# Filler matmuls on idle PSUM banks and wider router products in the TensorE schedule of a fused attention and MoE layer

A Trainium2 kernel in raw Bass, reviewed for correctness before it was run.

## The reference

~~~python
import numpy as np
import jax
import jax.numpy as jnp
def _softmax(x, axis=-1):
    return jax.nn.softmax(x, axis=axis)
def _gelu(x):
    return jax.nn.gelu(x, approximate=True)
def _silu(x):
    return jax.nn.silu(x)
def _sigmoid(x):
    return jax.nn.sigmoid(x)
def _layernorm(x, axis=-1, eps=1e-05):
    m = jnp.mean(x, axis=axis, keepdims=True)
    v = jnp.var(x, axis=axis, keepdims=True)
    return (x - m) / jnp.sqrt(v + eps)
def _scatter_add(tgt, idx, src, axis=0):
    return tgt.at[idx].add(src)
def _segment_sum(src, seg, n):
    return jax.ops.segment_sum(src, seg, n)
kernel_name = 'mk_seq_preln_d1_jaxref_r8_724a04'
def setup_inputs(seed: int=0):
    np.random.seed(seed)
    _w = jnp.asarray
    def _L0_attn_setup():
        import jax, jax.numpy as jnp
        import numpy as np
        B, S, D, H = (4, 1024, 128, 16)
        HD = D // H
        def elu_feature_map(x):
            return jax.nn.elu(x) + 1.0
        key = jax.random.key(seed)
        k1, k2, k3 = jax.random.split(key, 3)
        x = jax.random.normal(k1, (B, S, D), dtype=jnp.float32)
        w_qkv = jax.random.normal(k2, (3 * D, D), dtype=jnp.float32) * D ** (-0.5)
        w_out = jax.random.normal(k3, (D, D), dtype=jnp.float32) * D ** (-0.5)
        return {'x': x, 'w_qkv': w_qkv, 'w_out': w_out}
    _L0_attn_in = _L0_attn_setup()
    def _L0_ffn_setup():
        import jax, jax.numpy as jnp
        import numpy as np
        import math
        B, S, H, I, E = (4, 256, 128, 512, 8)
        TOP_K = 2
        CAPACITY_FACTOR = 1.25
        key = jax.random.key(seed)
        k1, k2, k3, k4, k5 = jax.random.split(key, 5)
        x = jax.random.normal(k1, (B, S, H), dtype=jnp.float32)
        W_router = jax.random.normal(k2, (E, H), dtype=jnp.float32) * (1.0 / math.sqrt(H))
        b_router = jnp.zeros((E,), dtype=jnp.float32)
        experts_inter = jax.random.normal(k3, (E, H, I), dtype=jnp.float32) * 0.02
        experts_out = jax.random.normal(k4, (E, I, H), dtype=jnp.float32) * 0.02
        return {'x': x, 'W_router': W_router, 'b_router': b_router, 'experts_inter': experts_inter, 'experts_out': experts_out}
    _L0_ffn_in = _L0_ffn_setup()
    _d = {'L0_attn_x': _L0_attn_in['x'], 'L0_attn_w_qkv': _L0_attn_in['w_qkv'], 'L0_attn_w_out': _L0_attn_in['w_out'], 'L0_ffn_W_router': _L0_ffn_in['W_router'], 'L0_ffn_b_router': _L0_ffn_in['b_router'], 'L0_ffn_experts_inter': _L0_ffn_in['experts_inter'], 'L0_ffn_experts_out': _L0_ffn_in['experts_out']}
    _x0 = _d['L0_attn_x']
    _d['L0_attn_x'] = jax.random.normal(jax.random.fold_in(jax.random.key(seed), 1), (8, 1024, 128), dtype=_x0.dtype)
    del _x0
    return _d
def reference(L0_attn_x, L0_attn_w_qkv, L0_attn_w_out, L0_ffn_W_router, L0_ffn_b_router, L0_ffn_experts_inter, L0_ffn_experts_out):
    def _L0_attn_ref(x, w_qkv, w_out):
        import jax, jax.numpy as jnp
        import numpy as np
        B, S, D, H = (4, 1024, 128, 16)
        HD = D // H
        def elu_feature_map(x):
            return jax.nn.elu(x) + 1.0
        Bv, Sv, Dv = x.shape
        qkv = (x @ w_qkv.T).reshape(Bv, Sv, 3, H, HD)
        qkv = jnp.transpose(qkv, (2, 0, 3, 1, 4))
        q, k, v = (qkv[0], qkv[1], qkv[2])
        q = elu_feature_map(q)
        k = elu_feature_map(k)
        kv = jnp.einsum('bhsd,bhse->bhde', k, v)
        out = jnp.einsum('bhsd,bhde->bhse', q, kv)
        k_sum = k.sum(axis=2)
        normalizer = jnp.einsum('bhsd,bhd->bhs', q, k_sum)[..., None]
        normalizer = jnp.maximum(normalizer, 1e-06)
        out = (out / normalizer).transpose(0, 2, 1, 3).reshape(Bv, Sv, Dv)
        return out @ w_out.T
    def _L0_ffn_ref(x, W_router, b_router, experts_inter, experts_out):
        import jax, jax.numpy as jnp
        import numpy as np
        import math
        B, S, H, I, E = (4, 256, 128, 512, 8)
        TOP_K = 2
        CAPACITY_FACTOR = 1.25
        b, s, h = x.shape
        e = experts_inter.shape[0]
        T = b * s
        capacity = math.ceil(T / e * CAPACITY_FACTOR)
        x_flat = x.reshape(T, h)
        logits = x_flat @ W_router.T + b_router
        weights_flat = jax.nn.softmax(logits, axis=-1)
        top_vals, top_idx = jax.lax.top_k(weights_flat, TOP_K)
        topk_flat = jnp.zeros_like(weights_flat).at[jnp.arange(T)[:, None], top_idx].set(top_vals)
        routing_mask = (topk_flat > 0).astype(jnp.int32)
        order = jnp.argsort(-routing_mask, axis=0, stable=True)
        sorted_mask = jnp.take_along_axis(routing_mask, order, axis=0)
        sorted_mask = sorted_mask[:capacity]
        sorted_idx = order[:capacity]
        used_tokens = (sorted_idx * sorted_mask).reshape(-1)
        mask_flat = sorted_mask.reshape(-1).astype(x.dtype)
        inputs_tokens = x_flat[used_tokens] * mask_flat[:, None]
        inputs_tokens = inputs_tokens.reshape(capacity, e, h)
        inputs_weights = jnp.take_along_axis(topk_flat, sorted_idx, axis=0)
        hmid = jnp.einsum('ceh,ehi->cei', inputs_tokens, experts_inter)
        hmid = jax.nn.relu(hmid)
        out = jnp.einsum('cei,eih->ceh', hmid, experts_out)
        out = out * inputs_weights[:, :, None]
        combined = jnp.zeros((T, h), dtype=x.dtype).at[used_tokens].add(out.reshape(-1, h))
        return combined.reshape(b, s, h)
    x = L0_attn_x
    x = x + _L0_attn_ref(_layernorm(x, axis=-1), L0_attn_w_qkv, L0_attn_w_out)
    x = x + _L0_ffn_ref(_layernorm(x, axis=-1), L0_ffn_W_router, L0_ffn_b_router, L0_ffn_experts_inter, L0_ffn_experts_out)
    return x
_drawn_inputs = setup_inputs
def setup_inputs(seed=0):
    import zlib
    import numpy as np
    out = dict(_drawn_inputs(seed))
    spreads = {'L0_ffn_b_router': (0.0, 0.8)}
    factors = {'L0_ffn_experts_inter': 2.682}
    for name, (base, spread) in spreads.items():
        noise = np.random.default_rng([zlib.crc32(name.encode()), seed]).standard_normal(out[name].shape)
        drawn = base * np.exp(spread * noise) if base else spread * noise
        out[name] = jnp.asarray(drawn.astype(out[name].dtype))
    for name, factor in factors.items():
        out[name] = (out[name] * factor).astype(out[name].dtype)
    return out
~~~

## The kernel before

This version passed the check below.

Parts that the change does not touch are left out, as marked.

~~~python
from contextlib import ExitStack
import concourse.bass as bass
from concourse import mybir
F32 = mybir.dt.float32
F32R = mybir.dt.float32r
BF16 = mybir.dt.bfloat16
I32 = mybir.dt.int32
U32 = mybir.dt.uint32
ALU = mybir.AluOpType
ACT = mybir.ActivationFunctionType
AX = mybir.AxisListType
P = 128
HEADS = 16
TOP = 2
LN_EPS = 1e-5
NORM_MIN = 1e-6
ON_QUEUE = 16
HEAD_WARM = (14, 8)
FAR = 16384.0
class Seq:
    def __init__(self, n, parity, half):
        self.n, self.u, self.half = n, parity, half
    @staticmethod
    def fixed(n):
        return Seq(n, n % 2, n // 2)
    def shift(self, k):
        if isinstance(self.n, int):
            return Seq.fixed(self.n + k)
        v = self.u + k
        return Seq(self.n + k, v % 2, self.half + v // 2)
def wait(eng, sem, value, most=None):
    if isinstance(value, int):
        if most is not None:
            value = min(value, most)
        if value <= 0:
            return
    eng.wait_ge(sem, value)
class Chain:
    def __init__(self, eng, sem, per, first=0):
        self.eng, self.sem, self.per, self.first = eng, sem, per, first
    def begin(self, b):
        self.base, self.j = (b.n - self.first) * self.per, 0
    def tick(self, ins):
        self.j += 1
        assert self.j <= self.per
        ins.then_inc(self.sem, 1)
        return self.j
    def after(self, j):
        self.eng.wait_ge(self.sem, self.base + j)
    def link(self, ins):
        self.after(self.tick(ins))
    def end(self):
        assert self.j == self.per, (self.j, self.per)
def moe_layer(nc, x, w_qkv, w_out, w_router, b_router, w_inter, w_exp_out, out):
    NB, S, D = x.shape
    E, _, I = w_inter.shape
    TILES = S // P
    CH = 2
    TC = TILES // CH
    HD = D // HEADS
    CAP = -(-NB * S * 5 // (E * 4))
    ET = CAP // P
    PAIR = 2
    NCH = ET // PAIR
    IB = I // P
    PAY = D + 2 * E
    ROWS = NB * S * TOP
    ON = D + HEADS
    AHEAD = 2
    CHUNKS = E * NCH
    KEPT = 16
    EARLY = 4
    assert D == P and CAP % P == 0 and ET % PAIR == 0 and TC * P == 512
    x_v = x.rearrange("b (p t) d -> b p t d", p=P)
    out_v = out.rearrange("b (p t) d -> b p t d", p=P)
    shares = nc.dram_tensor("shares", [ROWS, D], F32).ap()
    shares_v = shares.rearrange("(b p t) d -> b p (t d)", b=NB, p=P)
    places = nc.dram_tensor("places", [E * CAP, PAY], F32).ap()
    blank_v = places.rearrange("(e p t) c -> e p (t c)", e=E, p=P)
    places_v = places.rearrange("(e m p t) c -> e m p (t c)", e=E, m=NCH, p=P)
    w2_v = w_exp_out.rearrange("e (c p) h -> e p c h", p=P)
    with ExitStack() as ctx:
        def sb(name, shape, dt=F32):
            return ctx.enter_context(nc.sbuf_tensor(name, shape, dt))
        def sem(name):
            return ctx.enter_context(nc.semaphore(name))
        bank = [ctx.enter_context(nc.psum_tensor(f"bank{i}", [P, 512], F32)) for i in range(8)]
        ident = sb("ident", [P, P])
        ident_bf = sb("ident_bf", [P, P], BF16)
        before = sb("before", [P, P], BF16)
        ones_bf = sb("ones_bf", [P, P], BF16)
        head_mask = sb("head_mask", [P, HEADS, HD])
        head_sel = sb("head_sel", [P, HEADS])
        number_e = sb("number_e", [P, TILES, E])
        base_e = sb("base_e", [P, TILES, E])
        bias_e = sb("bias_e", [P, E])
        w_t = sb("w_t", [P, 4, P])
        wr_t = sb("wr_t", [P, E])
        minus_one = sb("minus_one", [P, 1])
        pair_id = sb("pair_id", [P, NB, TILES])
        xs = sb("xs", [P, NB, TILES, PAY])
        stats = sb("stats", [P, AHEAD + NB, 2 * TILES, 6])
        ln = sb("ln", [P, 2, 10, 2 * TILES])
        g_sb = sb("g_sb", [P, D + 1])
        gt_sb = sb("gt_sb", [P, D])
        kvn = sb("kvn", [P, ON])
        nrm = sb("nrm", [P, CH, TC * HEADS])
        rnrm = sb("rnrm", [P, CH, TC * HEADS])
        logit = sb("logit", [P, TILES, E])
        top_val = sb("top_val", [P, TILES, 8])
        top_idx = sb("top_idx", [P, TILES, 8], U32)
        expo = sb("expo", [P, TILES, E])
        total = sb("total", [P, 3, TILES])
        chosen = sb("chosen", [P, TOP, TILES, E])
        either = sb("either", [P, TILES, E])
        taken = sb("taken", [P, E])
        base_m = sb("base_m", [P, TILES, E])
        over = sb("over", [P, TILES, E])
        place = sb("place", [P, TILES, E])
        place_k = sb("place_k", [P, TOP, TILES, E])
        mask_bf = sb("mask_bf", [P, TILES, E], BF16)
        seen = sb("seen", [P, NB + 1, E], BF16)
        choice = sb("choice", [P, TOP, TILES])
        spot = sb("spot", [P, NB, TOP, TILES], I32)
        limit = sb("limit", [P, NCH])
        needs = sb("needs", [P, NCH, E], I32)
        ends = sb("ends", [P, NB - 1], I32)
        rows = sb("rows", [P, E, PAIR, PAY])
        w2 = sb("w2", [P, 2, IB, D])
        row_tokens = sb("row_tokens", [P, KEPT, PAIR], I32)
        with nc.sbuf_tensor("pair_late", [P, NB - EARLY, TILES, TOP, D], F32) as pair_late:
            pass
        w1_hl = [sb(f"w1_{h}", [P, E, I], F32R) for h in ("hi", "lo")]
        w2_hl = [sb(f"w2_{h}", [P, E, IB, D], F32R) for h in ("hi", "lo")]
        with nc.sbuf_tensor("x1t", [P, CH, 512], F32) as x1t:
            pass
        rt_hl = [sb(f"rt_{h}", [P, 2, PAIR * P], F32R) for h in ("hi", "lo")]
        with nc.sbuf_tensor("w_raw", [P, 4, P], F32) as w_raw:
            pass
        with nc.sbuf_tensor("short", [P, NCH, E, NB - 1], F32) as short, \
                nc.sbuf_tensor("late", [P, NCH, E], F32) as late, \
                nc.sbuf_tensor("not_full", [P, NB - 1, E], F32) as not_full, \
                nc.sbuf_tensor("last_chunk", [P, NB - 1, E], F32) as last_chunk, \
                nc.sbuf_tensor("last_of", [P, NB - 1], F32) as last_of:
            pass
        yt = sb("yt", [P, 2, PAIR * P])
        with nc.sbuf_tensor("w1", [P, E, I], F32) as w1:
            pass
        hid_hl = [sb(f"hid_{h}", [P, 2, IB, PAIR * P], F32R) for h in ("hi", "lo")]
        with nc.sbuf_tensor("empty", [P, ET, PAY], F32) as empty, \
                nc.sbuf_tensor("zeros", [P, TILES * TOP * D], F32) as zeros, \
                nc.sbuf_tensor("wr_raw", [E, P], F32) as wr_raw, \
                nc.sbuf_tensor("wr_raw_t", [P, E], F32) as wr_raw_t, \
                nc.sbuf_tensor("ones_f", [P, P], F32) as ones_f, \
                nc.sbuf_tensor("centre", [P, P], F32) as centre:
            pass
        yo = sb("yo", [P, KEPT, PAIR, D])
        with nc.sbuf_tensor("pair_early", [P, EARLY, TILES, TOP, D], F32) as pair_early:
# ... lines 159 to 213 left out
        pair_summed, out_ready, out_stored = sem("pair_summed"), sem("out_ready"), sem("out_stored")
        b_t0, b_t1, b_k, b_q, b_g, b_o0, b_o1, b_y = bank
        o_bank = [b_o0, b_o1]
        def k_bank(s, c):
            return b_o0 if c == 1 and isinstance(s.n, int) and s.n == 0 else b_k
        b_t = [b_t0, b_t1]
        GT0, KV0 = 160, 320
        POS0 = TILES * E
# ... lines 222 to 254 left out
        def _(sp):
# ... lines 256 to 261 left out
            sp.dma_start(wr_raw[:], w_router).then_inc(w_in, ON_QUEUE)
            sp.dma_start(bias_e[:], b_router.rearrange("(a e) -> a e", a=1).to_broadcast([P, E])).then_inc(wr_in, ON_QUEUE)
            load_x(Seq.fixed(1))
            with sp.Fori(1, NB // 2) as i:
# ... lines 266 to 302 left out
        def _(pool):
# ... lines 304 to 324 left out
            g.iota(number_e[:], pattern=[[0, TILES], [1, E]], base=0, channel_multiplier=0,
                   allow_small_or_imprecise_dtypes=True).then_inc(const_done, 1)
            g.iota(base_e[:], pattern=[[0, TILES], [CAP, E]], base=int(FAR), channel_multiplier=0,
                   allow_small_or_imprecise_dtypes=True).then_inc(const_done, 1)
            g.iota(pair_id[:], pattern=[[TOP * S, NB], [TOP, TILES]], base=0, channel_multiplier=TOP * TILES,
                   allow_small_or_imprecise_dtypes=True).then_inc(payload_ids, 1)
            g.iota(limit[:], pattern=[[PAIR * P, NCH]], base=PAIR * P, channel_multiplier=0,
                   allow_small_or_imprecise_dtypes=True).then_inc(limits_set, 1)
            def arrived(b):
                pool.wait_ge(sent[b], TILES * TOP * ON_QUEUE)
# ... lines 335 to 406 left out
        def _(pe):
            mm, turn = nc.tensor.matmul, nc.tensor.transpose
            pe.wait_ge(const_done, 8)
            pe.wait_ge(w_in, 3 * ON_QUEUE)
            for c in range(4):
                turn(b_t0[:, c * P:(c + 1) * P], w_raw[:, c, :], ident[:])
            turn(b_t1[:, 0:E], wr_raw[:], ident[0:E, 0:E]).then_inc(w_turned, 1)
            def plus_one(b_out):
                mm(b_out[:].rearrange("p (k n) -> p k n", n=P), ones_bf[0:1, :],
                   ones_bf[0:1, :].rearrange("p (a n) -> p a n", a=1).to_broadcast([1, TC, P]), start=True, stop=False)
            def turn_x(s, c):
                pe.wait_ge(xn_ready, s.n * CH + (c + 1))
                wait(pe, x1t_ready[c], s.n - 1)
                for k in range(TC):
                    ins = turn(b_t[c][:, k * P:(k + 1) * P], xn[:, s.u, c * TC + k, 0:D], ident[:])
                ins.then_inc(x_turned[c], 1)
            def make_k(s, c):
                pe.wait_ge(xt_ready[c], s.n + 1)
                b = k_bank(s, c)
                if b is b_k:
                    wait(pe, phik_ready, s.n * CH + c)
                plus_one(b)
                for k in range(TC):
                    ins = mm(b[:, k * P:(k + 1) * P], xt[:, c, k * P:(k + 1) * P], w_t[:, 1, :],
                             start=False, stop=(k == TC - 1))
                ins.then_inc(k_made, 1)
            def make_q(s, c):
                pe.wait_ge(xt_ready[c], s.n + 1)
                wait(pe, phiq_ready, s.n * CH + c)
                plus_one(b_q)
                mm(b_q[:], w_t[:, 0, :], xt[:, c, :], start=False, stop=True).then_inc(q_made, 1)
            def make_g(s, c):
                pe.wait_ge(phik_ready, s.n * CH + (c + 1))
                if c == 0:
                    wait(pe, kvn_ready, s.n)
                for k in range(TC):
                    ins = mm(b_g[:, 0:D + 1], phik[:, c, k * P:(k + 1) * P], xn[:, s.u, c * TC + k, :],
                             start=(c == 0 and k == 0), stop=(c == 1 and k == TC - 1))
                ins.then_inc(g_made if c else g_half, 1)
            def turn_g(s):
                pe.wait_ge(g_kept, s.n + 1)
                turn(b_g[:, GT0:GT0 + P], g_sb[:, 0:D], ident[:]).then_inc(g_turned, 1)
            def make_kv(s):
                pe.wait_ge(gt_kept, s.n + 1)
                mm(b_g[:, KV0:KV0 + P], gt_sb[:], w_t[:, 2, :], start=True, stop=True).then_inc(kv_made, 1)
            def make_o(s, c):
                if c == 0:
                    pe.wait_ge(kvn_ready, s.n + 1)
                pe.wait_ge(phiq_ready, s.n * CH + (c + 1))
                wait(pe, o_ready, s.n * CH + c)
                for k in range(TC):
                    ins = mm(o_bank[k // 2][:, (k % 2) * 256:(k % 2) * 256 + ON],
                             phiqt[:, s.u, c, k * P:(k + 1) * P], kvn[:], start=True, stop=True)
                ins.then_inc(o_made, 1)
            def turn_o(s, c):
                pe.wait_ge(o_ready, s.n * CH + (c + 1))
                wait(pe, xt_ready[c], s.n + 2, NB)
                wait(pe, x1t_ready[c], s.n)
                for k in range(TC):
                    ins = turn(b_t[c][:, k * P:(k + 1) * P], on[:, c, k * P:(k + 1) * P], ident[:])
                ins.then_inc(o_turned[c], 1)
            def make_y(s, c):
                pe.wait_ge(ot_ready[c], s.n + 1)
                if c == 0:
                    wait(pe, places_read, s.n)
                else:
                    pe.wait_ge(x1_ready, s.n * CH + 1)
                for k in range(TC):
                    ins = mm(b_y[:, k * P:(k + 1) * P], ot[:, c, k * P:(k + 1) * P], w_t[:, 3, :],
                             start=True, stop=True)
                ins.then_inc(y_made, 1)
            def turn_x1(s, c):
                pe.wait_ge(x1_ready, s.n * CH + (c + 1))
                wait(pe, ot_ready[c], s.n + 1)
                for k in range(TC):
                    ins = turn(b_t[c][:, k * P:(k + 1) * P], xs[:, s.n, c * TC + k, 0:D], ident[:])
                ins.then_inc(x1_turned[c], 1)
            def route(s, c):
                pe.wait_ge(x1t_ready[c], s.n + 1)
                if c == 0:
                    pe.wait_ge(x1_ready, s.n * CH + CH)
                    pe.wait_ge(wr_centred, 1)
                for k in range(TC):
                    j = c * TC + k
                    ins = mm(b_y[:, j * E:(j + 1) * E], x1t[:, c, k * P:(k + 1) * P], wr_t[:],
                             start=True, stop=True)
                if c == 1:
                    ins.then_inc(logits_made, 1)
            def positions(s):
                pe.wait_ge(mask_ready, s.n + 1)
                pos = b_y[:, POS0:2 * POS0].rearrange("p (t e) -> p t e", e=E)
                mm(pos, ones_bf[:], seen[:, s.n:s.n + 1, :].to_broadcast([P, TILES, E]),
                   start=True, stop=False)
                for j in range(TILES):
                    m = mask_bf[:, j:j + 1, :]
                    if j < TILES - 1:
                        mm(pos[:, j + 1:, :], ident_bf[:], m.to_broadcast([P, TILES - 1 - j, E]),
                           start=False, stop=False)
                    ins = mm(pos, before[:], m.to_broadcast([P, TILES, E]), start=False, stop=(j == TILES - 1))
                ins.then_inc(pos_made, 1)
            def centre_w1(e):
                if e == 0:
                    pe.wait_ge(w1_in, E * ON_QUEUE)
                    pe.wait_ge(centre_set, 1)
                    pe.wait_ge(phik_ready, NB * CH)
                elif e == 1:
                    pe.wait_ge(phiq_ready, NB * CH)
                wait(pe, w1_lo_ready, e - 1)
                mm(w1_bank(e)[:], centre[:], w1[:, e, :], start=True, stop=True).then_inc(w1_centred, 1)
            def count():
                pe.wait_ge(spots_ready, NB - 1)
                mm(b_g[:, 0:(NB - 1) * E], ones_bf[:], seen[:, 1:NB, :].rearrange("p b e -> p (b e)"),
                   start=True, stop=True).then_inc(counts_made, 1)
            def head():
                a, b = Seq.fixed(0), Seq.fixed(1)
                turn_x(a, 0)
                turn_x(a, 1)
                make_k(a, 0)
                make_k(a, 1)
                make_q(a, 0)
                make_g(a, 0)
                make_q(a, 1)
                make_g(a, 1)
                turn_x(b, 0)
                turn_g(a)
                turn_x(b, 1)
                make_kv(a)
                make_o(a, 0)
                make_k(b, 0)
                make_o(a, 1)
                turn_o(a, 0)
                make_y(a, 0)
                make_k(b, 1)
                turn_o(a, 1)
                make_y(a, 1)
                turn_x1(a, 0)
                make_q(b, 0)
                turn_x1(a, 1)
                route(a, 0)
                route(a, 1)
                make_g(b, 0)
                make_q(b, 1)
                make_g(b, 1)
                positions(a)
            def step(do, t):
                if t == NB + 1:
                    count()
                do(turn_g, 1)
                do(turn_x1, 2, 1, first=1)
                do(route, 2, 0, first=1)
                if t == NB + 1:
                    centre_w1(7)
                do(make_kv, 1)
                do(route, 2, 1, first=1)
                do(make_o, 1, 0)
                if t == NB:
                    centre_w1(0)
                do(turn_x, 0, 0)
                do(make_k, 0, 0)
                do(make_o, 1, 1)
                if t == NB:
                    centre_w1(1)
                do(turn_x, 0, 1)
                do(turn_o, 1, 0)
                do(positions, 2, first=1)
                if t == NB:
                    centre_w1(2)
                    centre_w1(3)
                do(make_q, 0, 0)
                do(make_k, 0, 1)
                do(make_y, 1, 0)
                do(turn_o, 1, 1)
                if t == NB:
                    centre_w1(4)
                do(make_g, 0, 0)
                do(make_y, 1, 1)
                if t == NB:
                    centre_w1(5)
                do(make_q, 0, 1)
                do(make_g, 0, 1)
                do(turn_x1, 1, 0)
                if t == NB:
                    centre_w1(6)
            for k in range(HEAD_WARM[0]):
                turn(b_o1[:, 0:P], ident[:], ident[:])
            pe.wait_ge(w_kept, 1)
            mm(b_y[:, 0:E], ones_f[:], wr_raw_t[:], start=True, stop=True).then_inc(wr_summed, 1)
            for k in range(HEAD_WARM[1]):
                turn(b_o1[:, 0:P], ident[:], ident[:])
            head()
            run(pe, step, 2, NB + 1, (NB + 2, NB + 2))
            def products(out, weights, moving):
                terms = [(w[a], x[b]) for w, x in zip(weights, moving) for a, b in ((0, 0), (0, 1), (1, 0))]
                for j, (w, x) in enumerate(terms):
                    ins = mm(out, w, x, start=(j == 0), stop=(j == len(terms) - 1))
                return ins
            def turn_rows(c):
                e, v = c % E, c % 2
                pe.wait_ge(rows_in[e], (c // E + 1) * ON_QUEUE)
                wait(pe, rt_lo_ready, c - 1)
                for k in range(PAIR):
                    ins = turn(bank[v][:, k * P:(k + 1) * P], rows[:, e, k, 0:D], ident[:])
                ins.then_inc(r_turned, 1)
            def hidden(c):
                e, v = c % E, c % 2
                if c == 0:
                    pe.wait_ge(w1_lo_ready, E)
                if c == 1:
                    pe.wait_ge(needs_set, 1)
                pe.wait_ge(rt_lo_ready, c + 1)
                for i in range(IB):
                    ins = products(bank[2 + 2 * v + i // 2][:, (i % 2) * 256:(i % 2) * 256 + PAIR * P],
                                   [[w[:, e, i * P:(i + 1) * P] for w in w1_hl]], [[r[:, v, :] for r in rt_hl]])
                    if i % 2:
                        ins.then_inc(h_made, 1)
            def expert_out(c):
                e, v = c % E, c % 2
                if c == 0:
                    pe.wait_ge(w2_lo_ready, E)
                if c == 1:
                    pe.wait_ge(places_read, NB)
                pe.wait_ge(h_lo_ready, c * 2 + 2)
                wait(pe, yo_ready, c - 1)
                products(bank[6 + v][:, 0:PAIR * P],
                         [[w[:, e, i, :] for w in w2_hl] for i in range(IB)],
                         [[h[:, v, i, :] for h in hid_hl] for i in range(IB)]).then_inc(e_made, 1)
            def turn_y(c):
                v = c % 2
                pe.wait_ge(yt_ready, c + 1)
                for k in range(PAIR):
                    ins = turn(bank[6 + v][:, 256 + k * P:256 + (k + 1) * P], yt[:, v, k * P:(k + 1) * P], ident[:])
                ins.then_inc(y_turned, 1)
            walk(turn_rows, hidden, expert_out, turn_y)
        @block.scalar
        def _(act):
            f = nc.scalar.activation
            def first_norm(s, c):
                if c == 0:
                    act.wait_ge(ln_ready, s.n + 1)
                    wait(act, g_made, s.n - 1)
                elif isinstance(s.n, int) and s.n == 0:
                    act.wait_ge(half_normed, 1)
                    act.sem_inc(xn_ready, 1)
                    return
                for j in range(c * TC, (c + 1) * TC):
                    ins = f(xn[:, s.u, j, 0:D], xs[:, s.n, j, 0:D], ACT.Identity,
                            bias=ln[:, s.u, 9, TILES + j:TILES + j + 1], scale=ln[:, s.u, 8, TILES + j:TILES + j + 1])
                ins.then_inc(xn_ready, 1)
            def keep_xt(s, c):
                act.wait_ge(x_turned[c], s.n + 1)
                wait(act, q_made, (s.n - 1) * CH + (c + 1))
                nc.scalar.copy(xt[:, c, :], b_t[c][:]).then_inc(xt_ready[c], 1)
            def exp_k(s, c):
                act.wait_ge(k_made, s.n * CH + (c + 1))
                wait(act, phik_ready, (s.n - 1) * CH + (c + 1))
                f(kx[:, c, :], k_bank(s, c)[:], ACT.Exp, bias=minus_one[:]).then_inc(k_exp, 1)
            def exp_q(s, c):
                act.wait_ge(q_made, s.n * CH + (c + 1))
                wait(act, phiq_ready, (s.n - 1) * CH + (c + 1))
                f(qx[:, c, :], b_q[:], ACT.Exp, bias=minus_one[:]).then_inc(q_exp, 1)
            def keep_g(s):
                act.wait_ge(g_made, s.n + 1)
                wait(act, kvn_ready, s.n)
                nc.scalar.copy(g_sb[:], b_g[:, 0:D + 1]).then_inc(g_kept, 1)
            def keep_gt(s):
                act.wait_ge(g_turned, s.n + 1)
                nc.scalar.copy(gt_sb[:], b_g[:, GT0:GT0 + P]).then_inc(gt_kept, 1)
            def keep_ot(s, c):
                act.wait_ge(o_turned[c], s.n + 1)
                wait(act, y_made, (s.n - 1) * CH + (c + 1))
                nc.scalar.copy(ot[:, c, :], b_t[c][:]).then_inc(ot_ready[c], 1)
            def rough_root(s):
# ... lines 679 to 682 left out
            def keep_x1t(s, c):
                act.wait_ge(x1_turned[c], s.n + 1)
                wait(act, logits_made, s.n)
                nc.scalar.copy(x1t[:, c, :], b_t[c][:]).then_inc(x1t_ready[c], 1)
            def exp_logits(s):
                wait(act, mask_ready, s.n)
# ... lines 689 to 788 left out
        def _(dve):
# ... lines 790 to 831 left out
                ch.link(v.scalar_tensor_tensor(out=r[:, 8, :], in0=r[:, 7, :], scalar=1.5, in1=r[:, 6, :],
                                               op0=ALU.add, op1=ALU.mult))
                ch.end()
                v.scalar_tensor_tensor(out=r[:, 9, :], in0=r[:, 0, :], scalar=-0.5, in1=r[:, 8, :],
                                       op0=ALU.mult, op1=ALU.mult).then_inc(ln_ready, 1)
            def phi_k(s, c):
                dve.wait_ge(k_exp, s.n * CH + (c + 1))
                wait(dve, g_made if c else g_half, s.n)
                v.scalar_tensor_tensor(out=phik[:, c, :], in0=k_bank(s, c)[:], scalar=1.0, in1=kx[:, c, :],
                                       op0=ALU.max, op1=ALU.min).then_inc(phik_ready, 1)
            def phi_q(s, c):
                dve.wait_ge(q_exp, s.n * CH + (c + 1))
                wait(dve, o_made, (s.n - 1) * CH)
                v.scalar_tensor_tensor(out=phiqt[:, s.u, c, :], in0=b_q[:], scalar=1.0, in1=qx[:, c, :],
                                       op0=ALU.max, op1=ALU.min).then_inc(phiq_ready, 1)
            def mask_kv(s):
                dve.wait_ge(kv_made, s.n + 1)
                wait(dve, o_made, s.n * CH)
                v.tensor_tensor(kvn[:, 0:D], b_g[:, KV0:KV0 + P], head_mask[:].rearrange("p h j -> p (h j)"),
                                ALU.mult)
                v.tensor_scalar(kvn[:, D:ON], head_sel[:], g_sb[:, D:D + 1], None, ALU.mult).then_inc(kvn_ready, 1)
            def normalise_o(s, c):
                dve.wait_ge(o_made, s.n * CH + (c + 1))
                wait(dve, o_turned[c], s.n)
                ch = o_links
                if c == 0:
                    ch.begin(s)
                else:
                    ch.base, ch.j = s.n * ch.per, ch.per // 2
                def heads(h):
                    return slice(h * 2 * HEADS, (h + 1) * 2 * HEADS)
                floored = [ch.tick(v.tensor_scalar(
                    nrm[:, c, heads(h)].rearrange("p (k n) -> p k n", k=2),
                    o_bank[h][:].rearrange("p (k n) -> p k n", n=256)[:, :, D:ON], NORM_MIN, None, ALU.max))
                    for h in range(2)]
                inverse = []
                for h in range(2):
                    ch.after(floored[h])
                    inverse.append(ch.tick(v.reciprocal(rnrm[:, c, heads(h)], nrm[:, c, heads(h)])))
                for h in range(2):
                    ch.after(inverse[h])
                    src = o_bank[h][:].rearrange("p (k n) -> p k n", n=256)[:, :, 0:D]
                    r = rnrm[:, c, heads(h)].rearrange("p (k h a) -> p k h a", k=2, a=1)
                    ins = v.tensor_tensor(
                        on[:, c, h * 256:(h + 1) * 256].rearrange("p (k h j) -> p k h j", k=2, j=HD),
                        src.rearrange("p k (h j) -> p k h j", j=HD), r.to_broadcast([P, 2, HEADS, HD]), ALU.mult)
                ins.then_inc(o_ready, 1)
            def residual(s, c):
                dve.wait_ge(y_made, s.n * CH + (c + 1))
                half = xs[:, s.n, c * TC:(c + 1) * TC, 0:D]
                v.tensor_tensor(half, b_y[:].rearrange("p (t d) -> p t d", d=D), half, ALU.add).then_inc(x1_ready, 1)
                dve.wait_ge(x1_ready, s.n * CH + (c + 1))
                for k in range(TC):
                    ins = v.bn_stats(stats[:, s.n + AHEAD, c * TC + k, :], half[:, k, :])
                if c == CH - 1:
                    ins.then_inc(stats2_ready, 1)
            def bcast_e(m):
                return m[:].rearrange("p (a e) -> p a e", a=1).to_broadcast([P, TILES, E])
            def wide(m):
                return m.rearrange("p (t a) -> p t a", a=1).to_broadcast([P, TILES, E])
            def choose(s):
                dve.wait_ge(logits_made, s.n + 1)
                dve.wait_ge(ln_ready, s.n + (AHEAD + 1))
                ch = choose_links
                ch.begin(s)
                v.tensor_tensor(logit[:], b_y[:, 0:TILES * E].rearrange("p (t e) -> p t e", e=E),
                                wide(ln[:, s.u, 8, 0:TILES]), ALU.mult).then_inc(logits_kept, 1)
                dve.wait_ge(logits_kept, s.n + 1)
                ch.link(v.tensor_tensor(logit[:], logit[:], bcast_e(bias_e), ALU.add))
                for k in range(TILES):
                    ins = v.max(top_val[:, k, :], logit[:, k, :])
                ch.link(ins)
                v.tensor_tensor(expo[:], logit[:], top_val[:, :, 0:1].to_broadcast([P, TILES, E]),
                                ALU.subtract).then_inc(shifted, 1)
                for k in range(TILES):
                    ins = v.max_index(top_idx[:, k, :], top_val[:, k, :], logit[:, k, :])
                ch.link(ins)
                ch.link(v.tensor_tensor(
                    chosen[:], number_e[:].rearrange("p (a t) e -> p a t e", a=1).to_broadcast([P, TOP, TILES, E]),
                    top_idx[:, :, 0:TOP].rearrange("p t (k a) -> p k t a", a=1).to_broadcast([P, TOP, TILES, E]),
                    ALU.is_equal))
                ch.end()
                v.tensor_tensor(either[:], chosen[:, 0], chosen[:, 1], ALU.add)
            def weigh(s):
                dve.wait_ge(exps, s.n + 1)
                weight, number = xs[:, s.n, :, D:D + E], xs[:, s.n, :, D + E:PAY].bitcast(I32)
                ch = weigh_links
                ch.begin(s)
                summed = ch.tick(v.tensor_reduce(total[:, 0, :], expo[:], AX.X, ALU.add))
                v.tensor_tensor(number, chosen[:, 1], wide(pair_id[:, s.n, :]), ALU.add)
                ch.after(summed)
                ch.link(v.reciprocal(total[:, 1, :], total[:, 0, :]))
                ch.link(v.tensor_tensor(total[:, 2, :], total[:, 1, :], ln[:, s.u, 8, 0:TILES], ALU.mult))
                v.tensor_tensor(weight, expo[:], wide(total[:, 2, :]), ALU.mult)
                wait(dve, pos_made, s.n)
                v.scalar_tensor_tensor(out=mask_bf[:], in0=expo[:], scalar=0.0, in1=either[:],
                                       op0=ALU.is_gt, op1=ALU.mult).then_inc(mask_ready, 1)
                dve.wait_ge(mask_ready, s.n + 1)
                ch.link(v.scalar_tensor_tensor(out=base_m[:], in0=mask_bf[:], scalar=-FAR, in1=base_e[:],
                                               op0=ALU.mult, op1=ALU.add))
                ch.end()
            def find_places(s):
                dve.wait_ge(pos_made, s.n + 1)
                ch = place_links
                ch.begin(s)
                pos = b_y[:, POS0:2 * POS0].rearrange("p (t e) -> p t e", e=E)
                ch.tick(v.tensor_scalar(over[:], pos, float(CAP), FAR, ALU.is_ge, ALU.mult))
                v.tensor_tensor(place[:], pos, base_m[:], ALU.add).then_inc(places_read, 1)
                dve.wait_ge(places_read, s.n + 1)
                moved = ch.tick(v.tensor_tensor(place[:], place[:], over[:], ALU.add))
                v.tensor_reduce(taken[:], mask_bf[:].rearrange("p t e -> p e t"), AX.X, ALU.add)
                ch.after(moved)
                ch.link(v.tensor_tensor(
                    place_k[:].rearrange("p k t e -> p k (t e)"), chosen[:].rearrange("p k t e -> p k (t e)"),
                    place[:].rearrange("p (a t) e -> p a (t e)", a=1).to_broadcast([P, TOP, TILES * E]), ALU.mult))
                v.tensor_tensor(seen[:, s.n + 1], seen[:, s.n], taken[:], ALU.add)
                ch.link(v.tensor_reduce(choice[:], place_k[:], AX.X, ALU.add))
                ch.end()
                v.tensor_copy(spot[:, s.n], choice[:]).then_inc(spots_ready, 1)
            def keep_weights():
                dve.wait_ge(w_turned, 1)
                v.tensor_copy(w_t[:].rearrange("p c d -> p (c d)"), b_t0[:])
                v.tensor_copy(wr_raw_t[:], b_t1[:, 0:E])
                dve.wait_ge(const_done, 8)
                v.tensor_copy(ident_bf[:], ident[:]).then_inc(w_kept, 1)
                v.tensor_scalar(centre[:], ident[:], -1.0 / D, None, ALU.add).then_inc(centre_set, 1)
            def half_norm():
                dve.wait_ge(ln_ready, 1)
                for j in range(TC, TILES):
                    ins = v.tensor_scalar(xn[:, 0, j, 0:D], xs[:, 0, j, 0:D], ln[:, 0, 8, TILES + j:TILES + j + 1],
                                          ln[:, 0, 9, TILES + j:TILES + j + 1], ALU.mult, ALU.add)
                ins.then_inc(half_normed, 1)
            def centre_router():
                dve.wait_ge(wr_in, ON_QUEUE)
                dve.wait_ge(payload_ids, 1)
                dve.wait_ge(wr_summed, 1)
                v.scalar_tensor_tensor(out=wr_t[:], in0=b_y[:, 0:E], scalar=-1.0 / D, in1=wr_raw_t[:],
                                       op0=ALU.mult, op1=ALU.add).then_inc(wr_centred, 1)
            def head():
# ... lines 971 to 1008 left out
            def find_needs():
                dve.wait_ge(limits_set, 1)
                dve.wait_ge(counts_made, 1)
                v.tensor_tensor(
                    short[:], b_g[:, 0:(NB - 1) * E].rearrange("p (a b e) -> p a e b", a=1, e=E).to_broadcast([P, NCH, E, NB - 1]),
                    limit[:].rearrange("p (m a b) -> p m a b", a=1, b=1).to_broadcast([P, NCH, E, NB - 1]),
                    ALU.is_lt).then_inc(needs_chain, 1)
                dve.wait_ge(needs_chain, 1)
# ... lines 1017 to 1105 left out
_INS = ["L0_attn_x", "L0_attn_w_qkv", "L0_attn_w_out", "L0_ffn_W_router", "L0_ffn_b_router",
        "L0_ffn_experts_inter", "L0_ffn_experts_out"]
_OUTS = [((8, 1024, 128), "float32")]
def kernel(**inputs):
# ... lines 1110 to 1115 left out
    for name in _INS:
        a = _np.ascontiguousarray(inputs[name])
        arrays[f"in_{name}_dram"] = a
        args.append(nc.dram_tensor(f"in_{name}_dram", a.shape, _mybir.dt.from_np(a.dtype), kind="ExternalInput").ap())
    for i, (shape, dtype) in enumerate(_OUTS):
        dt = _mybir.dt.from_np(_np.dtype(dtype))
        args.append(nc.dram_tensor(f"out_{i}_dram", shape, dt, kind="ExternalOutput").ap())
# ... lines 1123 to 1127 left out
~~~

## The change

The change keeps TensorE busy through stretches where it would otherwise wait on other engines, so that its clock does not fall back to the slow rate. `keep_clock` issues full-width bf16 products of `ident_bf` into a bank that is idle at that point and whose contents nobody will read. The router products are also widened: each token tile multiplies against `WIDE` repeated copies of `wr_t`, and `choose` reads only the first copy of each group. No semaphore and no intended result changes.

~~~diff
--- before.py
+++ after.py
@@ -69,8 +69,10 @@
     AHEAD = 2
     CHUNKS = E * NCH
     KEPT = 16
     EARLY = 4
+    WIDE = 4
+    COLD = (2, 3, 4)
     assert D == P and CAP % P == 0 and ET % PAIR == 0 and TC * P == 512
     x_v = x.rearrange("b (p t) d -> b p t d", p=P)
     out_v = out.rearrange("b (p t) d -> b p t d", p=P)
     shares = nc.dram_tensor("shares", [ROWS, D], F32).ap()
@@ -487,9 +489,11 @@
                     pe.wait_ge(x1_ready, s.n * CH + CH)
                     pe.wait_ge(wr_centred, 1)
                 for k in range(TC):
                     j = c * TC + k
-                    ins = mm(b_y[:, j * E:(j + 1) * E], x1t[:, c, k * P:(k + 1) * P], wr_t[:],
+                    ins = mm(b_y[:, j * WIDE * E:(j + 1) * WIDE * E].rearrange("p (a e) -> p a e", e=E),
+                             x1t[:, c, k * P:(k + 1) * P],
+                             wr_t[:].rearrange("p (a e) -> p a e", a=1).to_broadcast([P, WIDE, E]),
                              start=True, stop=True)
                 if c == 1:
                     ins.then_inc(logits_made, 1)
             def positions(s):
@@ -516,8 +520,12 @@
             def count():
                 pe.wait_ge(spots_ready, NB - 1)
                 mm(b_g[:, 0:(NB - 1) * E], ones_bf[:], seen[:, 1:NB, :].rearrange("p b e -> p (b e)"),
                    start=True, stop=True).then_inc(counts_made, 1)
+            def keep_clock(n, free):
+                for k in range(n):
+                    mm(free[:].rearrange("p (a n) -> p a n", n=P), ident_bf[:],
+                       ident_bf[:].rearrange("p (a n) -> p a n", a=1).to_broadcast([P, TC, P]), start=True, stop=True)
             def head():
                 a, b = Seq.fixed(0), Seq.fixed(1)
                 turn_x(a, 0)
                 turn_x(a, 1)
@@ -527,8 +535,9 @@
                 make_g(a, 0)
                 make_q(a, 1)
                 make_g(a, 1)
                 turn_x(b, 0)
+                keep_clock(6, b_o1)
                 turn_g(a)
                 turn_x(b, 1)
                 make_kv(a)
                 make_o(a, 0)
@@ -546,8 +555,9 @@
                 route(a, 1)
                 make_g(b, 0)
                 make_q(b, 1)
                 make_g(b, 1)
+                keep_clock(4, b_o1)
                 positions(a)
             def step(do, t):
                 if t == NB + 1:
                     count()
@@ -557,21 +567,28 @@
                 if t == NB + 1:
                     centre_w1(7)
                 do(make_kv, 1)
                 do(route, 2, 1, first=1)
+                if t in COLD:
+                    keep_clock(6, b_o1)
                 do(make_o, 1, 0)
                 if t == NB:
                     centre_w1(0)
                 do(turn_x, 0, 0)
                 do(make_k, 0, 0)
+                if t == NB:
+                    keep_clock(5, b_t1)
                 do(make_o, 1, 1)
                 if t == NB:
                     centre_w1(1)
                 do(turn_x, 0, 1)
                 do(turn_o, 1, 0)
+                if t == NB + 1:
+                    keep_clock(10, b_o1)
                 do(positions, 2, first=1)
                 if t == NB:
                     centre_w1(2)
+                    keep_clock(5, b_t1)
                     centre_w1(3)
                 do(make_q, 0, 0)
                 do(make_k, 0, 1)
                 do(make_y, 1, 0)
@@ -609,8 +626,9 @@
                 ins.then_inc(r_turned, 1)
             def hidden(c):
                 e, v = c % E, c % 2
                 if c == 0:
+                    keep_clock(8, b_o1)
                     pe.wait_ge(w1_lo_ready, E)
                 if c == 1:
                     pe.wait_ge(needs_set, 1)
                 pe.wait_ge(rt_lo_ready, c + 1)
@@ -893,9 +911,9 @@
                 dve.wait_ge(logits_made, s.n + 1)
                 dve.wait_ge(ln_ready, s.n + (AHEAD + 1))
                 ch = choose_links
                 ch.begin(s)
-                v.tensor_tensor(logit[:], b_y[:, 0:TILES * E].rearrange("p (t e) -> p t e", e=E),
+                v.tensor_tensor(logit[:], b_y[:, 0:TILES * WIDE * E].rearrange("p (t e) -> p t e", e=WIDE * E)[:, :, 0:E],
                                 wide(ln[:, s.u, 8, 0:TILES]), ALU.mult).then_inc(logits_kept, 1)
                 dve.wait_ge(logits_kept, s.n + 1)
                 ch.link(v.tensor_tensor(logit[:], logit[:], bcast_e(bias_e), ALU.add))
                 for k in range(TILES):
~~~

## The check

The check is the build for the chip, then a run in the instruction-level simulator with its race detector on. The run must end, and the outputs must be finite and agree with the reference within bounds. The ways it can end:

A. it passes
B. a data race: two accesses to the same memory (SBUF, PSUM or DRAM) that nothing orders, a PSUM bank conflict among them
C. a semaphore race: a wait that different increments can meet, or an increment or clear that is not ordered with a wait and can change what the wait sees
D. deadlock or hang: instructions wait on each other for ever, whether the build finds the cycle, the simulator stops, or the run times out
E. NaN or inf turns up in an output or on the way
F. wrong values: finite, but they differ from the reference by more than the check allows
G. a read of memory that was never written or still holds another tile's data, or an access out of bounds
H. the build refuses the kernel: no space, an operand or instruction that the hardware rules do not allow, or a check of the builder such as low-precision accumulation
I. the chip stops the program with an error

## The review, before the run

No semaphore is added and no increment count moves. The risks are filler writes onto live PSUM data, the larger router footprint in `b_y`, and operand legality.

**`b_y`, the router footprint (least trust).** `route` used to fill columns 0:64, next to the positions at `POS0:2 * POS0` = 64:128. It now fills 8 × 4 × 8 = 256 columns, so the logits of tiles 2 and 3 (from columns 64 and 96) share space with the positions. Each direction needs an order.
- Positions over logits: `positions(s)` waits `mask_ready` at `s.n + 1`. DVE issues that increment in `weigh(s)`, after `choose(s)` read the logits and waited on its own `logits_kept`. Safe.
- Router over older positions: `make_y(s, 0)` already overwrites half the bank, and `make_y` always covers all 512 columns. It waits `places_read` for `s.n`, and `route(s, ·)` follows it on PE. Safe.
- Router over attention output: `route(s, 0)` waits `x1_ready` at `s.n * CH + CH`, so both residual reads are done. Safe.
- PE order is route(t-2), positions(t-2), make_y(t-1) in each step. The head keeps the same order for batch 0.

**Reader layout.** Tile j is written at 32j..32j+32. `choose` views 256 columns as [P, 8, 32] and takes `[:, :, 0:E]`, which is the first copy of tile j. The shape [P, 8, 8] matches `wide(ln...)`. All columns read were written, and fp32 values are unchanged.

**Accumulation bits.** The Trainium skill's PSUM page says a starting matmul clears bits over the whole bank, not data. Each router product both starts and stops, so nothing is lost. `positions` opens with a `start=True` product over its whole region. No filler falls inside an open group of its own bank; the group spanning `make_g(s, 0)` and `make_g(s, 1)` lives in `b_g`.

**Fillers on `b_o1`.** The same page makes bank overlap between engines an error, so the last reader must be finished.
- First head call: only warm-up transposes have touched the bank. Batch 0's borrowed key bank is `b_o0`, not `b_o1`.
- Second head call: `turn_o(a, 1)` has waited `o_ready` ≥ 2. That increment sits on the last multiply, which reads `o_bank[1]`. The earlier floor reads are ordered through `ch.after(floored[h])`.
- t = 2, 3, 4: the filler precedes `make_o(t-1, 0)`. The preceding `turn_o(t-2, 1)` waited `o_ready` ≥ 2(t-1), so `make_o(t-2, 1)` has been consumed.
- t = 9: `turn_o(7, 1)` in step 8 waited `o_ready` ≥ 16, and no further `make_o` exists.
- `hidden(0)`: the next user of bank 6 is `expert_out(0)`, which needs `hidden(0)` first. `hidden` itself uses banks 2 to 5 and `turn_rows` uses banks 0 and 1.

**Fillers on `b_t1` at t = 8.** The last content is `turn_x1(6, 1)`. `route(6, 1)` waits `x1t_ready[1]` ≥ 7, so ACT has copied it out. `turn_x(8, 1)` does not exist, and the next writer, `turn_o(7, 1)`, comes after both fillers on PE. The definition of `w1_bank` is not shown. The guards `phik_ready`, `phiq_ready` and `w1_lo_ready, e - 1` fit two alternating banks, `b_k` and `b_q`.

**Operands.** `ident_bf` is a persistent tile written under `w_kept`, which PE waits for before the head. The filler output is [128, 4, 128] = 512 fp32, one bank, in the same form as `plus_one`. The fp32 router product with a zero-step moving pattern is new for that dtype, but the pattern is an ordinary one with 32 columns.

**Step index.** `t in COLD` needs integer `t`. The existing `t == NB` tests rely on the same thing, and the `(NB + 2, NB + 2)` argument reads as an empty loop range.

**Deadlock.** Fillers wait on nothing and signal nothing, so they only delay PE.

Chances: A 93%, B 2.5%, C 0.3%, D 0.4%, E 0.3%, F 1.5%, G 0.5%, H 1.3%, I 0.2%.
Forecast: A.

## The result

The version passed the check. It also gave the right result on a Trainium2 chip.

## An earlier try

An earlier version of this change failed with a data race:

~~~text
PsumBankConflict: PSUM bank conflict (core 0): DVE READ(bank6) and the earlier PE WRITE(bank6) both use PSUM bank 6, partitions 0-31, and nothing orders them: the earlier instruction is PE instruction #797 and engine DVE is only synchronized with PE instructions through #776. Two engines may not access one 2048-byte PSUM bank within the same 32-partition quadrant at the same time, reads included and whether or not their bytes overlap (here partitions 0-127 on PE and 0-127 on DVE): the bank is one single-ported RAM per partition and the hardware does not arbitrate. On trn2 the NEFF runs to completion and NRT reports TRAINIUM_NC_ERROR_TYPE_PSUM_COLLISION (NRT_EXEC_COMPLETED_WITH_ERR, code 1004), a colliding read can return corrupted data and a colliding Activation or DVE write is mostly dropped; measured for every pairing of a PE write, an Activation read or write and a DVE read or write in one block, clean across quadrants and across banks. Order the two with a semaphore wait, or put them on different banks. (neuron-cc's scheduler fences such pairs, in a pass concourse does not run; Tile serializes the accesses to each PSUM bank.)
[cut]
~~~

From that version to this one:

~~~diff
--- before.py
+++ after.py
@@ -515,33 +515,34 @@
                     pe.wait_ge(phik_ready, NB * CH)
                 elif e == 1:
                     pe.wait_ge(phiq_ready, NB * CH)
                 wait(pe, w1_lo_ready, e - 1)
                 mm(w1_bank(e)[:], centre[:], w1[:, e, :], start=True, stop=True).then_inc(w1_centred, 1)
             def count():
                 pe.wait_ge(spots_ready, NB - 1)
                 mm(b_g[:, 0:(NB - 1) * E], ones_bf[:], seen[:, 1:NB, :].rearrange("p b e -> p (b e)"),
                    start=True, stop=True).then_inc(counts_made, 1)
-            def keep_clock(n):
+            def keep_clock(n, free):
                 for k in range(n):
-                    mm(b_o1[:, ON:256], ident_bf[:], ident_bf[:, 0:256 - ON], start=True, stop=True)
+                    mm(free[:].rearrange("p (a n) -> p a n", n=P), ident_bf[:],
+                       ident_bf[:].rearrange("p (a n) -> p a n", a=1).to_broadcast([P, TC, P]), start=True, stop=True)
             def head():
                 a, b = Seq.fixed(0), Seq.fixed(1)
                 turn_x(a, 0)
                 turn_x(a, 1)
                 make_k(a, 0)
                 make_k(a, 1)
                 make_q(a, 0)
                 make_g(a, 0)
                 make_q(a, 1)
                 make_g(a, 1)
                 turn_x(b, 0)
-                keep_clock(24)
+                keep_clock(6, b_o1)
                 turn_g(a)
                 turn_x(b, 1)
                 make_kv(a)
                 make_o(a, 0)
                 make_k(b, 0)
                 make_o(a, 1)
                 turn_o(a, 0)
                 make_y(a, 0)
                 make_k(b, 1)
@@ -549,50 +550,50 @@
                 make_y(a, 1)
                 turn_x1(a, 0)
                 make_q(b, 0)
                 turn_x1(a, 1)
                 route(a, 0)
                 route(a, 1)
                 make_g(b, 0)
                 make_q(b, 1)
                 make_g(b, 1)
-                keep_clock(16)
+                keep_clock(4, b_o1)
                 positions(a)
             def step(do, t):
                 if t == NB + 1:
                     count()
                 do(turn_g, 1)
                 do(turn_x1, 2, 1, first=1)
                 do(route, 2, 0, first=1)
                 if t == NB + 1:
                     centre_w1(7)
                 do(make_kv, 1)
                 do(route, 2, 1, first=1)
                 if t in COLD:
-                    keep_clock(24)
+                    keep_clock(6, b_o1)
                 do(make_o, 1, 0)
                 if t == NB:
                     centre_w1(0)
                 do(turn_x, 0, 0)
                 do(make_k, 0, 0)
                 if t == NB:
-                    keep_clock(20)
+                    keep_clock(5, b_t1)
                 do(make_o, 1, 1)
                 if t == NB:
                     centre_w1(1)
                 do(turn_x, 0, 1)
                 do(turn_o, 1, 0)
                 if t == NB + 1:
-                    keep_clock(40)
+                    keep_clock(10, b_o1)
                 do(positions, 2, first=1)
                 if t == NB:
                     centre_w1(2)
-                    keep_clock(20)
+                    keep_clock(5, b_t1)
                     centre_w1(3)
                 do(make_q, 0, 0)
                 do(make_k, 0, 1)
                 do(make_y, 1, 0)
                 do(turn_o, 1, 1)
                 if t == NB:
                     centre_w1(4)
                 do(make_g, 0, 0)
                 do(make_y, 1, 1)
@@ -620,19 +621,19 @@
                 e, v = c % E, c % 2
                 pe.wait_ge(rows_in[e], (c // E + 1) * ON_QUEUE)
                 wait(pe, rt_lo_ready, c - 1)
                 for k in range(PAIR):
                     ins = turn(bank[v][:, k * P:(k + 1) * P], rows[:, e, k, 0:D], ident[:])
                 ins.then_inc(r_turned, 1)
             def hidden(c):
                 e, v = c % E, c % 2
                 if c == 0:
-                    keep_clock(30)
+                    keep_clock(8, b_o1)
                     pe.wait_ge(w1_lo_ready, E)
                 if c == 1:
                     pe.wait_ge(needs_set, 1)
                 pe.wait_ge(rt_lo_ready, c + 1)
                 for i in range(IB):
                     ins = products(bank[2 + 2 * v + i // 2][:, (i % 2) * 256:(i % 2) * 256 + PAIR * P],
                                    [[w[:, e, i * P:(i + 1) * P] for w in w1_hl]], [[r[:, v, :] for r in rt_hl]])
                     if i % 2:
                         ins.then_inc(h_made, 1)
~~~

## Which parts matter

Each of these was run through the same check:

- the change without its part at lines 531 to 550 (from `turn_g(a)`) of the kernel before: passed the check

## Why

**What the earlier try shows.** Its fillers all wrote `b_o1`, which is `bank[6]`, and it failed with an unordered `PE WRITE(bank6)` and `DVE READ(bank6)`.

Counting one PE instruction per `mm` or `turn` places both numbers in the message.
- Before `head()`: 5 + 14 + 1 + 8 = 28.
- `head()` with its 24 and 16 fillers: 158.
- Step t = 2: 84, of which 24 are fillers.
- Steps t = 3 and 4: 112 each. Steps t = 5, 6 and 7: 88 each.
- Step t = 8 = `NB`, through `make_o(7, 0)`: 1 + 4 + 4 + 1 + 4 + 4 = 18.

The sum is 776, the last matmul of `make_o(7, 0)`, which carries `o_made`. `centre_w1(0)` is then #777. `keep_clock(20)` is #778 to #797, so #797 is the last of those fillers.

In DVE's code, `normalise_o` waits `dve.wait_ge(o_made, s.n * CH + (c + 1))`, and its floor step reads both `o_bank` halves. That wait covers PE only through #776, so nothing orders its read of bank 6 with the later fillers. Using only columns `ON:256`, which `normalise_o` does not read, gave no protection, because the rule goes by bank and quadrant.

The second filler of step 8 had the same weakness. `make_o(7, 1)` is issued before it, and `turn_o(7, 0)` waits only for `o_ready` ≥ 15.

**Why `b_t1` holds at t = 8.** Its last content comes from `turn_x1(6, 1)`. `route(6, 1)` waits `pe.wait_ge(x1t_ready[c], s.n + 1)`, so ACT's copy is finished. There is no `turn_x(8, 1)`, and `turn_o(7, 1)` comes after both fillers on PE.

**Why `b_o1` holds elsewhere.**
- The first head call comes before any `make_o`, and batch 0 borrows only `b_o0` as a key bank.
- The second head call follows `turn_o(a, 1)`, which waits `o_ready` ≥ 2.
- At t = 2, 3 and 4 the filler stands before `make_o(t-1, 0)`, after `turn_o(t-2, 1)` waited `o_ready` ≥ 2(t-1). One call later, after `make_o(t-1, 0)`, it would be open to the same race (not run).
- At t = 9, `turn_o(7, 1)` has waited `o_ready` ≥ 16.
- In `hidden(0)` it stands before the first `expert_out`.

Fillers now cover the whole bank. Among unread attention output they would also destroy values. No such output is live at the chosen places.

**The wider router.** Tile j takes columns 32j to 32j + 32, so tiles 2 and 3 lie over the positions at 64:128. `positions` waits `mask_ready` at `s.n + 1`, which `weigh` raises after `choose` has copied the logits and waited on `logits_kept`. Older positions are protected by `wait(pe, places_read, s.n)` in `make_y`, which PE issues before `route` of the same batch. Leaving the reader on the old dense 64 columns would have taken only copies of tiles 0 and 1 as logits (not run).

**What the runs settle.** The change without both head fillers also passed, so correctness does not rest on them. The router widening was in both the failing and the passing version, and it was not run alone. No run shows whether any filler saves time. `w1_bank` and the loop helpers are left out above; beyond the instruction counts above, only the clean pass and the chip run speak for them.

## On a chip

This version already gave the right result on a Trainium2 chip, so correctness there does not hang on the simulator alone. A simulator pass leaves open whether the fillers keep the PE clock at its fast rate. That aim rests on the skill's account of the clock gate in its TensorE page, and nothing shown measures time.

## The review in hindsight

The forecast was right. The deciding step was to find, for each filler, the last reader of its bank and the PE wait that closes that read: `o_ready` for `b_o1`, and `x1t_ready[1]` ≥ 7 for `b_t1` at t = 8. That is the order the earlier try lacked.

The review did not say why step 8 uses `b_t1` at all. Asking whether `b_o1` could serve there would have shown the sharpest edge of the design: after `make_o(7, 0)` raises `o_made`, DVE reads bank 6.

It ranked the router footprint as least trusted. The only recorded failure came from a filler bank instead.

One statement is wrong. "`make_y(s, 0)` already overwrites half the bank" does not fit the code, since each `make_y` call writes four blocks of 128 columns, all 512. The conclusion stands, because the next clause gives the full width. `w1_bank` was rightly marked as not shown.

## What to carry to other kernels

When filler matmuls are added to keep TensorE busy, treat each as a write to its whole PSUM bank. Find the last reader of that bank on another engine and the wait on PE that closes that read before the filler. Columns that nobody reads do not make a bank free: the earlier try raced while its fillers wrote only columns that `normalise_o` does not read. A bank idle at one point of the step may be under read just after the next product signals, so check every call site separately.
